# A change to a kernel

A Trainium2 kernel in Tile for eight cores. Each change is traced through the code before it is run; then its result is given, and at the end why.

## The inputs

From the reference program:

~~~python
kernel_name = 'mk_seq_postln_d1_jaxref_r8_4b2c8f'
~~~

The reference program's inputs, by name, type and shape, before any split over the cores:

~~~text
L0_attn_hidden: bfloat16 [4, 1024, 128]
L0_attn_norm1_w: bfloat16 [128]
L0_attn_norm2_w: bfloat16 [128]
L0_attn_g_wq: bfloat16 [128, 128]
L0_attn_g_kv_down: bfloat16 [128, 32]
L0_attn_g_k_up: bfloat16 [32, 32]
L0_attn_g_v_up: bfloat16 [32, 32]
L0_attn_g_wo: bfloat16 [128, 128]
L0_attn_l_wq: bfloat16 [128, 128]
L0_attn_l_wk: bfloat16 [128, 32]
L0_attn_l_wv: bfloat16 [128, 32]
L0_attn_l_wo: bfloat16 [128, 128]
L0_ffn_sg_w: bfloat16 [256, 128]
L0_ffn_su_w: bfloat16 [256, 128]
L0_ffn_sd_w: bfloat16 [128, 256]
L0_ffn_router_w: bfloat16 [8, 128]
L0_ffn_routing_bias: bfloat16 [8]
L0_ffn_wg: bfloat16 [8, 256, 128]
L0_ffn_wu: bfloat16 [8, 256, 128]
L0_ffn_wd: bfloat16 [8, 128, 256]
~~~

## The kernel

This version passes the check below.

~~~python
import numpy as np
import ml_dtypes
from concourse import mybir
import concourse.bass as bass
from concourse.replica_groups import get_hbm_peer
from concourse.libnrt import (
    PhysicalAddress,
    get_dma_mask_from_physical,
    logical_to_physical_core_id,
)
F32 = mybir.dt.float32
BF = mybir.dt.bfloat16
FH = mybir.dt.float16
I32 = mybir.dt.int32
A = mybir.ActivationFunctionType
Op = mybir.AluOpType
AX = mybir.AxisListType
Pool = mybir.EngineType.Pool
S, D, HD, NG, NKV = 1024, 128, 8, 4, 4
E_N, I_N = 8, 256
QK_EPS = 1e-6
LN_EPS = 1e-5
SCALE = 1.0 / np.sqrt(8.0).astype(np.float32)
SMAX = float(8.0 * SCALE)
NEG = -30000.0
def input_shard_spec():
    return {"L0_attn_hidden": (("core_a", "core_b"), None, None)}
def _consts():
    r = np.arange(128)
    g, kv, d = r // 32, (r // 8) % 4, r % 8
    c32 = np.arange(32)
    kl, k64, k32, q32 = r // 64, r % 64, r % 32, np.arange(32)
    b = {}
    b["ident"] = np.eye(128)
    b["tri"] = np.where(np.arange(64)[None, :] >= k64[:, None], 0.0, NEG)
    b["epsm"] = np.full((128, 128), 1e-6 / 128)
    b["onec"] = np.full((128, 1), 1.0 / 128)
    perm = np.zeros((128, 128))
    perm[kv * 32 + g * 8 + d, r] = 1.0
    b["perm"] = perm
    lo = np.where(q32[None, :] >= k32[:, None], 0.0, NEG)
    hi = np.where(q32[None, :] < k32[:, None], 0.0, NEG)
    b["lmask"] = np.concatenate([hi, lo, hi, lo, hi, lo, hi, lo], 1)
    h = {}
    h["dones"] = (kl[:, None] == ((c32 // 8) % 2)[None, :]).astype(float)
    h["lv"] = (r[:, None] // 32 == (c32 // 8)[None, :]).astype(float)
    f = {}
    f["blk8"] = (r[:, None] // 8 == r[None, :] // 8) / 8.0
    f["idf"] = np.eye(128)
    def rope(base, t, dd):
        inv = 1.0 / base ** (np.arange(0, 8, 2, dtype=np.float32) / np.float32(8))
        ang = t.astype(np.float32) * inv.astype(np.float32)[dd // 2][:, None]
        return np.cos(ang), np.sin(ang) * np.where(dd % 2 == 0, -1.0, 1.0)[:, None]
    tk = (256 * (r // 32))[:, None] + np.arange(256)[None, :]
    f["cosk"], f["sink"] = rope(np.float32(1e6), tk, d)
    f["kmask4"] = np.repeat((kv[:, None] == np.arange(4)[None, :]).astype(float), 32, axis=1)
    tq = np.broadcast_to(np.arange(S)[None, :], (128, S))
    cq, sq = rope(np.float32(1e6), tq, d)
    fq = {"cosq0": cq[:, :512], "sinq0": sq[:, :512], "cosq1": cq[:, 512:], "sinq1": sq[:, 512:]}
    hb_b, hb_h, hb_f = [], [], []
    for hb in range(2):
        hh, bb, ff = {}, {}, {}
        hh["vmask"] = ((c32 // 8)[None, :] == (2 * hb + kl)[:, None]).astype(float)
        for j in range(2):
            hh[f"sel{j}"] = (
                ((r % 32)[:, None] == (r % 32)[None, :]) & (kv[None, :] == 2 * hb + j)
            ).astype(float)
        lm0 = b["lmask"].copy()
        if hb == 0:
            lm0[:, :32] = NEG
        bb["lmask0"] = lm0
        cl, sl = [], []
        for u in range(4):
            t0 = 256 * u + 128 * hb
            t = np.concatenate([t0 + np.arange(128), t0 - 32 + np.arange(160)])
            t = np.broadcast_to(np.maximum(t, 0)[None, :], (128, 288))
            c_, s_ = rope(np.float32(1e4), t, d)
            cl.append(c_)
            sl.append(s_)
        ff["cosl"], ff["sinl"] = np.concatenate(cl, 1), np.concatenate(sl, 1)
        hb_b.append(bb)
        hb_h.append(hh)
        hb_f.append(ff)
    return b, h, f, fq, hb_b, hb_h, hb_f
def _pack(cols, dt):
    off, parts, o = {}, [], 0
    for k, v in cols.items():
        off[k] = (o, v.shape[1])
        o += v.shape[1]
        parts.append(np.asarray(v, np.float32))
    return off, np.concatenate(parts, 1).astype(dt)
def kernel(tc, ins, outs):
    nc = tc.nc
    V, ACT, PE, GP = nc.vector, nc.scalar, nc.tensor, nc.gpsimd
    x_d = ins["L0_attn_hidden"]
    out_d = outs[0]
    bf = ml_dtypes.bfloat16
    cb, ch, cf, cfq, hb_b, hb_h, hb_f = _consts()
    boff, bblob = _pack(cb, bf)
    hoff, hblob = _pack(ch, np.float16)
    foff, fblob = _pack(cf, np.float32)
    qoff, qblob = _pack(cfq, np.float32)
    tbo, tb0 = _pack(hb_b[0], bf)
    tho, th0 = _pack(hb_h[0], np.float16)
    tfo, tf0 = _pack(hb_f[0], np.float32)
    bblob_d = nc.inline_tensor(bblob, name="c_b")
    hblob_d = nc.inline_tensor(hblob, name="c_h")
    fblob_d = nc.inline_tensor(fblob, name="c_f")
    qblob_d = nc.inline_tensor(qblob, name="c_q")
    tb_d = nc.inline_tensor(np.stack([tb0, _pack(hb_b[1], bf)[1]]), name="c_tb")
    th_d = nc.inline_tensor(np.stack([th0, _pack(hb_h[1], np.float16)[1]]), name="c_th")
    tf_d = nc.inline_tensor(np.stack([tf0, _pack(hb_f[1], np.float32)[1]]), name="c_tf")
    oneh = np.zeros((8, 8, 128), np.float32)
    for e in range(8):
        oneh[e, e, :] = 1.0
    oneh_d = nc.inline_tensor(oneh.reshape(8, 1024).astype(bf), name="c_oneh")
    with (
        tc.sbuf_pool(name="cst", bufs=1) as cst,
        tc.sbuf_pool(name="big", bufs=1) as big,
        tc.sbuf_pool(name="wk", bufs=2) as wk,
        tc.sbuf_pool(name="pt", bufs=3) as ptp,
        tc.psum_pool(name="psc", bufs=2) as psc,
        tc.psum_pool(name="pod", bufs=1) as pod,
        tc.psum_pool(name="pwk", bufs=2) as pwk,
        tc.psum_pool(name="pls", bufs=1) as pls,
    ):
        hb = nc.sync.partition_id() % 2
        hbv = nc.vector.partition_id() % 2
        def load(eng, shape, dt, src, name):
            t = cst.tile(shape, dt, name=name)
            eng.dma_start(out=t[:], in_=src)
            return t
        xt = big.tile([128, 8, 128], BF, name="xt")
        xv = x_d.rearrange("o (t p) d -> p (o t) d", p=128)
        nc.sync.dma_start(out=xt[:, 0:4, :], in_=xv[:, 0:4, :])
        nc.scalar.dma_start(out=xt[:, 4:8, :], in_=xv[:, 4:8, :])
        sb = load(nc.sync, list(bblob.shape), BF, bblob_d[:, :], "sb")
        wq = load(nc.scalar, [128, 128], BF, ins["L0_attn_g_wq"][:, :], "wq")
        kvd = load(nc.gpsimd, [128, 32], BF, ins["L0_attn_g_kv_down"][:, :], "kvd")
        kvu = cst.tile([32, 64], BF, name="kvu")
        nc.scalar.dma_start(out=kvu[:, 0:32], in_=ins["L0_attn_g_k_up"][:, :])
        nc.scalar.dma_start(out=kvu[:, 32:64], in_=ins["L0_attn_g_v_up"][:, :])
        w1b = load(nc.gpsimd, [128, 1], BF, ins["L0_attn_norm1_w"].rearrange("(p o) -> p o", o=1), "w1b")
        sf = load(nc.sync, list(fblob.shape), F32, fblob_d[:, :], "sf")
        sth = load(nc.sync, list(th0.shape), FH, th_d[bass.ds(hb, 1), :, :].rearrange("o p c -> p (o c)"), "sth")
        sq_c = cst.tile([128, 2048], F32, name="sq_c")
        nc.sync.dma_start(out=sq_c[:, 0:1024], in_=qblob_d[:, 0:1024])
        sh = load(nc.scalar, list(hblob.shape), FH, hblob_d[:, :], "sh")
        nc.sync.dma_start(out=sq_c[:, 1024:2048], in_=qblob_d[:, 1024:2048])
        w2b = load(nc.gpsimd, [128, 1], BF, ins["L0_attn_norm2_w"].rearrange("(p o) -> p o", o=1), "w2b")
        wog = load(nc.sync, [128, 128], BF, ins["L0_attn_g_wo"][:, :], "wog")
        lwq = load(nc.sync, [128, 128], BF, ins["L0_attn_l_wq"][:, :], "lwq")
        lwkv = cst.tile([128, 64], BF, name="lwkv")
        nc.sync.dma_start(out=lwkv[:, 0:32], in_=ins["L0_attn_l_wk"][:, :])
        nc.sync.dma_start(out=lwkv[:, 32:64], in_=ins["L0_attn_l_wv"][:, :])
        wol = load(nc.sync, [128, 128], BF, ins["L0_attn_l_wo"][:, :], "wol")
        xo = big.tile([128, 4, 128], BF, name="xo")
        xs = x_d.rearrange("o (u b p) d -> (o b) p u d", b=2, p=128)
        nc.sync.dma_start(out=xo[:], in_=xs[bass.ds(hb, 1)].rearrange("o p u d -> (o p) u d"))
        xh = big.tile([32, 4, 128], BF, name="xh")
        x2d = x_d.rearrange("o t d -> (o t) d")
        nc.sync.dma_start(out=xh[:, 0, :], in_=x2d[bass.ds(hb * 96, 32), :])
        for u in range(1, 4):
            nc.sync.dma_start(out=xh[:, u, :], in_=x2d[bass.ds(hb * 128 + (256 * u - 32), 32), :])
        stb = load(nc.sync, list(tb0.shape), BF, tb_d[bass.ds(hb, 1), :, :].rearrange("o p c -> p (o c)"), "stb")
        stf = load(nc.sync, list(tf0.shape), F32, tf_d[bass.ds(hb, 1), :, :].rearrange("o p c -> p (o c)"), "stf")
        onehs = load(nc.sync, [8, 1024], BF, oneh_d[:, :], "onehs")
        rwb = load(nc.gpsimd, [128, 8], BF, ins["L0_ffn_router_w"].rearrange("e h -> h e"), "rwb")
        rbias_b = load(
            nc.gpsimd, [128, 8], BF, ins["L0_ffn_routing_bias"].rearrange("(o e) -> o e", o=1).to_broadcast([128, 8]), "rbb"
        )
        wgn = big.tile([128, 18, 128], BF, name="wgn")
        wun = big.tile([128, 18, 128], BF, name="wun")
        wdn = big.tile([128, 9, 256], BF, name="wdn")
        nc.sync.dma_start(out=wgn[:, 16:18, :], in_=ins["L0_ffn_sg_w"].rearrange("(c p) h -> p c h", p=128))
        nc.sync.dma_start(out=wun[:, 16:18, :], in_=ins["L0_ffn_su_w"].rearrange("(c p) h -> p c h", p=128))
        nc.sync.dma_start(out=wdn[:, 8, :], in_=ins["L0_ffn_sd_w"][:, :])
        nc.sync.dma_start(out=wgn[:, 0:16, :], in_=ins["L0_ffn_wg"].rearrange("e (c p) h -> p (e c) h", p=128))
        nc.sync.dma_start(out=wun[:, 0:16, :], in_=ins["L0_ffn_wu"].rearrange("e (c p) h -> p (e c) h", p=128))
        nc.sync.dma_start(out=wdn[:, 0:8, :], in_=ins["L0_ffn_wd"].rearrange("e h i -> h e i"))
        def mk(tile, off):
            def get(name):
                o, n = off[name]
                return tile[:, o : o + n]
            return get
        B, H, F, Q = mk(sb, boff), mk(sh, hoff), mk(sf, foff), mk(sq_c, qoff)
        TB, TH, TF = mk(stb, tbo), mk(sth, tho), mk(stf, tfo)
        ident = B("ident")
        idf = F("idf")
        bias = cst.tile([128, 6], F32, name="bias")
        for i, v in enumerate((QK_EPS, LN_EPS, -SMAX, 1e-12, 0.0)):
            V.memset(bias[:, i : i + 1], v)
        b_qk, b_ln, b_mx, b_e2, b_0 = (bias[:, i : i + 1] for i in range(5))
        ACT.preload_act_table_set("natural_log_exp_and_others")
        bz = cst.tile([128, 1], F32, name="bz")
        rbuf = [big.tile([128, 160], F32, name=f"rbuf{u}") for u in range(4)]
        gat = [big.tile([128, 8, 2, 128], BF, name=f"gat{i}") for i in range(2)]
        x2n = big.tile([128, 4, 128], F32, name="x2n")
        x2T = big.tile([128, 512], BF, name="x2T")
        xw = big.tile([128, 8, 512], BF, name="xw")
        wgT = big.tile([128, 18, 128], BF, name="wgT")
        wuT = big.tile([128, 18, 128], BF, name="wuT")
        wdT = big.tile([128, 18, 128], BF, name="wdT")
        def wps(shape, dt=F32):
            return pwk.tile(shape, dt, name="wps", tag="wps")
        xT = big.tile([128, 1024], BF, name="xT")
        sqx = big.tile([128, 1024], BF, name="sqx")
        for h in range(2):
            pT = wps([128, 512], BF)
            for t in range(4):
                PE.transpose(pT[:, t * 128 : (t + 1) * 128], xt[:, h * 4 + t, :], ident)
            sl = slice(h * 512, (h + 1) * 512)
            if h == 0:
                V.tensor_copy(xT[:, sl], pT[:])
            else:
                ACT.copy(xT[:, sl], pT[:])
            GP.tensor_tensor(sqx[:, sl], xT[:, sl], xT[:, sl], op=Op.mult)
        w1 = cst.tile([128, 1], F32, name="w1")
        V.tensor_copy(w1[:], w1b[:])
        pk = wps([32, 128], BF)
        PE.transpose(pk[:], kvd[:], ident)
        kvdT = cst.tile([32, 128], BF, name="kvdT")
        V.tensor_copy(kvdT[:], pk[:])
        pkv = wps([128, 64])
        PE.matmul(pkv[:], kvdT[:], kvu[:], start=True, stop=True)
        def swap(eng, t):
            a = t[:, 0, :].rearrange("p (a b) -> p a b", b=2)
            b = t[:, 1, :].rearrange("p (a b) -> p a b", b=2)
            eng.tensor_copy(b[:, :, 0:1], a[:, :, 1:2])
            eng.tensor_copy(b[:, :, 1:2], a[:, :, 0:1])
        def split(t, shape, nm):
            hi = cst.tile(shape, BF, name=nm + "h")
            lo = cst.tile(shape, BF, name=nm + "l")
            V.tensor_copy(hi[:], t[:])
            V.tensor_tensor(lo[:], t[:], hi[:], op=Op.subtract)
            return hi, lo
        kf = cst.tile([128, 3, 32], F32, name="kf")
        V.tensor_scalar(kf[:, 0, :], pkv[:, 0:32], w1[:], None, op0=Op.mult)
        V.tensor_scalar(kf[:, 2, :], pkv[:, 32:64], w1[:], None, op0=Op.mult)
        swap(V, kf)
        kfs = split(kf, [128, 3, 32], "kf")
        def perm_swap(wsrc, wsc, nm):
            t = cst.tile([128, 2, 128], F32, name=nm)
            V.tensor_scalar(
                t[:, 0, :].rearrange("p (g k d) -> p k g d", g=4, k=4),
                wsrc[:].rearrange("p (k g d) -> p k g d", k=4, g=4),
                wsc[:], None, op0=Op.mult,
            )
            swap(GP, t)
            return t
        qf = perm_swap(wq, w1, "qf")
        qfs = split(qf, [128, 2, 128], "qf")
        kps = wps([128, 2, 256])
        n = 0
        for i in range(2):
            for k in range(2):
                for c in range(4):
                    PE.matmul(
                        kps[32 * c : 32 * c + 32, k, :], kfs[i][:, k, :], xT[:, 256 * c : 256 * c + 256],
                        start=(i == 0 and k == 0), stop=(i == 1 and k == 1), tile_position=(0, 32 * c),
                    )
        ksq = wk.tile([128, 256], F32, name="ksq")
        ACT.activation(ksq[:], kps[:, 0, :], A.Square)
        kms = wps([128, 256])
        PE.matmul(kms[:], F("blk8"), ksq[:], start=True, stop=False)
        for c in range(4):
            PE.matmul(
                kms[32 * c : 32 * c + 32, :], B("epsm")[:, 0:32], sqx[:, 256 * c : 256 * c + 256],
                start=False, stop=True, tile_position=(0, 32 * c),
            )
        krs = wk.tile([128, 256], F32, name="krs")
        ACT.activation(krs[:], kms[:], A.Ln, bias=b_e2)
        ACT.activation(krs[:], krs[:], A.Exp, scale=-0.5)
        k1 = wk.tile([128, 256], F32, name="k1")
        k2 = wk.tile([128, 256], F32, name="k2")
        V.tensor_tensor(k1[:], kps[:, 0, :], F("cosk"), op=Op.mult)
        V.tensor_tensor(k2[:], kps[:, 1, :], F("sink"), op=Op.mult)
        V.tensor_tensor(k1[:], k1[:], k2[:], op=Op.add)
        khat = big.tile([128, 256], FH, name="khat")
        V.tensor_tensor(khat[:], k1[:], krs[:], op=Op.mult)
        kbd = big.tile([128, 16, 2, 64], FH, name="kbd")
        def kspread(c, eng):
            p = wps([128, 2, 256])
            for kl in range(2):
                r = slice(32 * c, 32 * c + 32)
                PE.matmul(
                    p[:, kl, :], TH(f"sel{kl}")[r, :], khat[r, :], start=(kl == 0), stop=(kl == 1), tile_position=(32 * c, 0)
                )
            o = kbd[:, 4 * c : 4 * c + 4, :, :].rearrange("p j l k -> p l j k")
            i = p[:].rearrange("p l (j k) -> p l j k", k=64)
            if eng is ACT:
                ACT.copy(o, i)
            else:
                eng.tensor_copy(o, i)
        qh = big.tile([128, 1024], FH, name="qh")
        def qchain(h):
            sl = slice(h * 512, (h + 1) * 512)
            pq = psc.tile([128, 2, 512], F32, name="scps", tag="scps")
            for k in range(2):
                for i in range(2):
                    PE.matmul(pq[:, k, :], qfs[i][:, k, :], xT[:, sl], start=(i == 0), stop=(i == 1))
            sq = wk.tile([128, 512], F32, name="sq")
            ACT.activation(sq[:], pq[:, 0, :], A.Square)
            ms = wps([128, 512])
            PE.matmul(ms[:], F("blk8"), sq[:], start=True, stop=False)
            PE.matmul(ms[:], B("epsm"), sqx[:, sl], start=False, stop=True)
            rs = wk.tile([128, 512], F32, name="rs")
            ACT.activation(rs[:], ms[:], A.Ln, bias=b_e2)
            ACT.activation(rs[:], rs[:], A.Exp, scale=-0.5)
            t1 = wk.tile([128, 512], F32, name="t1")
            t2 = wk.tile([128, 512], F32, name="t2")
            V.tensor_tensor(t1[:], pq[:, 0, :], Q(f"cosq{h}"), op=Op.mult)
            V.tensor_tensor(t2[:], pq[:, 1, :], Q(f"sinq{h}"), op=Op.mult)
            V.tensor_tensor(t1[:], t1[:], t2[:], op=Op.add)
            V.tensor_tensor(qh[:, sl], t1[:], rs[:], op=Op.mult)
        vbd = big.tile([128, 16, 32], FH, name="vbd")
        def vchain():
            rp = wps([128, 16])
            for kl in range(2):
                for j in range(16):
                    PE.matmul(
                        rp[64 * kl : 64 * kl + 64, j : j + 1], sqx[:, 64 * j : 64 * j + 64], B("onec"),
                        start=(j == 0), stop=(j == 15), tile_position=(0, 64 * kl),
                    )
            rv = wk.tile([128, 16], F32, name="rv")
            ACT.activation(rv[:], rp[:], A.Ln, bias=b_qk)
            ACT.activation(rv[:], rv[:], A.Exp, scale=-0.5)
            pv = wps([128, 16, 32])
            for kl in range(2):
                for j in range(16):
                    for i in range(2):
                        PE.matmul(
                            pv[64 * kl : 64 * kl + 64, j, :], xT[:, 64 * j : 64 * j + 64], kfs[i][:, 2, :],
                            start=(j == 0 and i == 0), stop=(j == 15 and i == 1), tile_position=(0, 64 * kl),
                        )
            vt = wk.tile([128, 16, 32], F32, name="vt")
            V.tensor_tensor(vt[:], pv[:], rv[:, :, None].to_broadcast([128, 16, 32]), op=Op.mult)
            V.tensor_tensor(vbd[:], vt[:], TH("vmask")[:, None, :].to_broadcast([128, 16, 32]), op=Op.mult)
        qchain(0)
        kspread(0, V)
        vchain()
        for g_ in gat:
            GP.memset(g_[:].rearrange("p a b c -> p (a b c)").bitcast(F32), 0.0)
        with tc.collective(
            replica_groups=[list(range(8))], shared_outs=[b[:] for b in rbuf] + [g_[:] for g_ in gat], sems=6
        ) as cc:
            oTu = [big.tile([128, 288], F32, name=f"oTu{u}") for u in range(4)]
            V.memset(oTu[0][:, 0:32], 0.0)
            def attention(u):
                od = pod.tile([128, 2, 256], F32, name="od", tag="od")
                q0 = 256 * u
                nk = 4 * u + 4
                for j0 in range(0, nk, 2):
                    offs = []
                    c = 0
                    for j in (j0, j0 + 1):
                        lo = max(0, 64 * j - q0)
                        offs.append((j, lo, c, 256 - lo))
                        c += 256 - lo
                    diag = 64 * j0 >= q0
                    for gp in range(2):
                        sp = psc.tile([128, 2, 512], F32, name="scps", tag="scps")
                        for m, (j, lo, co, n) in enumerate(offs):
                            for gi in range(2):
                                g = gp * 2 + gi
                                r = slice(32 * g, 32 * g + 32)
                                PE.matmul(
                                    sp[:, gi, co : co + n], kbd[r, j, :, :], qh[r, q0 + lo : q0 + 256],
                                    start=(m == 0), stop=(m == 1 and not diag), tile_position=(32 * g, 0),
                                )
                        if diag:
                            for m, (j, lo, co, n) in enumerate(offs):
                                for gi in range(2):
                                    PE.matmul(sp[:, gi, co : co + 64], ident, B("tri"), start=False, stop=(m == 1))
                        p = ptp.tile([128, 2, 512], FH, name="p", tag="p")
                        ACT.activation(p[:, :, 0:c], sp[:, :, 0:c], A.Exp, scale=float(SCALE), bias=b_mx)
                        for (j, lo, co, n) in offs:
                            for gi in range(2):
                                g = gp * 2 + gi
                                g2 = (g + 2) % 4
                                fl = dict(start=(j == 0 and gp == 0), stop=(j == nk - 1 and gp == 1))
                                PE.matmul(
                                    od[32 * g : 32 * g + 32, 0, lo:256], vbd[:, j, :], p[:, gi, co : co + n],
                                    tile_position=(0, 32 * g), **fl,
                                )
                                PE.matmul(
                                    od[32 * g2 : 32 * g2 + 32, 1, lo:256], H("dones"), p[:, gi, co : co + n],
                                    tile_position=(0, 32 * g2), **fl,
                                )
                rc = wk.tile([128, 256], F32, name="rc")
                ACT.activation(rc[:], od[:, 1, :], A.Ln, bias=b_0)
                ACT.activation(rc[:], rc[:], A.Exp, scale=-1.0)
                V.tensor_tensor(oTu[u][0:64, 32:288], od[0:64, 0, :], rc[64:128, :], op=Op.mult)
                V.tensor_tensor(oTu[u][64:128, 32:288], od[64:128, 0, :], rc[0:64, :], op=Op.mult)
                if u > 0:
                    GP.tensor_copy(oTu[u][:, 0:32], oTu[u - 1][:, 256:288])
                for arm in tc.SwitchCoreId([Pool], n=128):
                    peer = get_hbm_peer(arm.pa)
                    ph = 1 - (arm.logical % 2)
                    cc.remote_dma(
                        rbuf[u][:], oTu[u][:, 128 * ph : 128 * ph + 160], remote_sem=cc.sems[u],
                        pid=peer.peer_pid, routing_id=peer.peer_routing_id, dma_engine_mask=peer.peer_dma_mask,
                    )
                cc.wait_inc(cc.sems[u], 16, acquire=[rbuf[u][:]])
            def local(u):
                om = wk.tile([128, 160], F32, name="om")
                V.tensor_tensor(om[:], oTu[u][:, bass.ds(hbv * 128, 160)], rbuf[u][:], op=Op.add)
                x1 = wps([128, 160])
                PE.matmul(x1[:], wogp[:], om[:], start=True, stop=False)
                PE.matmul(x1[:, 32:160], xo[:, u, :], ident, start=False, stop=False)
                PE.matmul(x1[:, 0:32], xh[:, u, :], ident[0:32, 0:32], start=False, stop=True)
                x1f = wk.tile([128, 160], F32, name="x1f")
                V.tensor_copy(x1f[:], x1[:])
                sx1 = wk.tile([128, 160], BF, name="sx1")
                ACT.activation(sx1[:], x1[:], A.Square)
                qa = wps([128, 288])
                PE.matmul(qa[:, 0:128], lqf[:, 0, :], x1f[:, 32:160], start=True, stop=False)
                PE.matmul(qa[:, 128:288], lkf[:, 0, :], x1f[:], start=False, stop=True)
                qb = wps([128, 288])
                PE.matmul(qb[:, 0:128], lqf[:, 1, :], x1f[:, 32:160], start=True, stop=False)
                PE.matmul(qb[:, 128:288], lkf[:, 1, :], x1f[:], start=False, stop=True)
                cosl = TF("cosl").rearrange("p (u t) -> p u t", u=4)[:, u, :]
                sinl = TF("sinl").rearrange("p (u t) -> p u t", u=4)[:, u, :]
                a1 = wk.tile([128, 288], F32, name="a1")
                a2 = wk.tile([128, 288], F32, name="a2")
                sq2 = wk.tile([128, 288], F32, name="sq2")
                ACT.activation(sq2[:], qa[:], A.Square)
                V.tensor_tensor(a1[:], qa[:], cosl, op=Op.mult)
                V.tensor_tensor(a2[:], qb[:], sinl, op=Op.mult)
                ms2 = wps([128, 288])
                PE.matmul(ms2[:], F("blk8"), sq2[:], start=True, stop=False)
                PE.matmul(ms2[:, 0:128], B("epsm"), sx1[:, 32:160], start=False, stop=False)
                PE.matmul(ms2[:, 128:288], B("epsm"), sx1[:], start=False, stop=True)
                rs2 = wk.tile([128, 288], F32, name="rs2")
                ACT.activation(rs2[:], ms2[:], A.Ln, bias=b_e2)
                ACT.activation(rs2[:], rs2[:], A.Exp, scale=-0.5)
                GP.tensor_tensor(a1[:], a1[:], a2[:], op=Op.add)
                qk = wk.tile([128, 288], F32, name="qk")
                V.tensor_tensor(qk[:], a1[:], rs2[:], op=Op.mult)
                lkb = wk.tile([128, 5, 4, 32], F32, name="lkb")
                km = F("kmask4").rearrange("p (v k) -> p v k", v=4)
                V.tensor_tensor(
                    lkb[:],
                    qk[:, 128:288].rearrange("p (b k) -> p b k", k=32)[:, :, None, :].to_broadcast([128, 5, 4, 32]),
                    km[:, None, :, :].to_broadcast([128, 5, 4, 32]),
                    op=Op.mult,
                )
                pr_ = wps([128, 5, 33])
                for kv_ in range(4):
                    for kb in range(5):
                        PE.matmul(
                            pr_[32 * kv_ : 32 * kv_ + 32, kb, 0:32], x1f[:, 32 * kb : 32 * kb + 32], lvf[:],
                            start=(kb == 0), stop=False, tile_position=(0, 32 * kv_),
                        )
                        PE.matmul(
                            pr_[32 * kv_ : 32 * kv_ + 32, kb, 32:33], sx1[:, 32 * kb : 32 * kb + 32], B("onec"),
                            start=False, stop=(kb == 4), tile_position=(0, 32 * kv_),
                        )
                rl = wk.tile([128, 5], F32, name="rl")
                ACT.activation(rl[:], pr_[:, :, 32], A.Ln, bias=b_qk)
                ACT.activation(rl[:], rl[:], A.Exp, scale=-0.5)
                lvt = wk.tile([128, 5, 32], F32, name="lvt")
                V.tensor_tensor(lvt[:], pr_[:, :, 0:32], rl[:, :, None].to_broadcast([128, 5, 32]), op=Op.mult)
                lvb = wk.tile([128, 5, 32], FH, name="lvb")
                V.tensor_tensor(lvb[:], lvt[:], H("lv")[:, None, :].to_broadcast([128, 5, 32]), op=Op.mult)
                segs = [(0, 0, 32, 0)] + [(kb, 32 * (kb - 1), 64, 32 + 64 * (kb - 1)) for kb in (1, 2, 3)] + [(4, 96, 32, 224)]
                lm = TB("lmask0") if u == 0 else B("lmask")
                lod = wps([128, 2, 128])
                for g in range(4):
                    g2 = (g + 2) % 4
                    sp = pls.tile([128, 256], F32, name="lsp", tag="lsp")
                    PE.matmul(sp[:], ident, lm, start=True, stop=False)
                    r = slice(32 * g, 32 * g + 32)
                    for (kb, qs, n, co) in segs:
                        PE.matmul(
                            sp[:, co : co + n], lkb[r, kb, :, :], qk[r, qs : qs + n],
                            start=False, stop=(kb == 4), tile_position=(32 * g, 0),
                        )
                    p = ptp.tile([128, 256], FH, name="lp", tag="lp")
                    ACT.activation(p[:], sp[:], A.Exp, scale=float(SCALE), bias=b_mx)
                    for ph in range(2):
                        for qb_ in range(4):
                            kb = qb_ + 1 if ph == 0 else qb_
                            co = (32 + 64 * (kb - 1)) if ph == 0 else (0 if kb == 0 else 64 * kb)
                            fl = dict(
                                start=(ph == 0 and qb_ == 0 and g < 2), stop=(ph == 1 and qb_ == 3 and g >= 2)
                            )
                            PE.matmul(
                                lod[32 * g : 32 * g + 32, 0, 32 * qb_ : 32 * qb_ + 32], lvb[:, kb, :],
                                p[:, co : co + 32], tile_position=(0, 32 * g), **fl,
                            )
                            PE.matmul(
                                lod[32 * g2 : 32 * g2 + 32, 1, 32 * qb_ : 32 * qb_ + 32], H("lv"),
                                p[:, co : co + 32], tile_position=(0, 32 * g2), **fl,
                            )
                lrc = wk.tile([128, 128], F32, name="lrc")
                ACT.activation(lrc[:], lod[:, 1, :], A.Ln, bias=b_0)
                ACT.activation(lrc[:], lrc[:], A.Exp, scale=-1.0)
                ol = wk.tile([128, 128], F32, name="ol")
                V.tensor_tensor(ol[0:64, :], lod[0:64, 0, :], lrc[64:128, :], op=Op.mult)
                V.tensor_tensor(ol[64:128, :], lod[64:128, 0, :], lrc[0:64, :], op=Op.mult)
                yp = wps([128, 128])
                PE.matmul(yp[:], om[:, 32:160], wogp[:], start=True, stop=False)
                PE.matmul(yp[:], ol[:], wolp[:], start=False, stop=True)
                y = wk.tile([128, 128], F32, name="y")
                V.scalar_tensor_tensor(y[:], xo[:, u, :], 2.0, yp[:], op0=Op.mult, op1=Op.add)
                st = wk.tile([128, 6], F32, name="st")
                mv = wk.tile([128, 2], F32, name="mv")
                V.bn_stats(st[:], y[:])
                V.bn_aggr(mv[:], st[:])
                rr = wk.tile([128, 1], F32, name="rr")
                ACT.activation(rr[:], mv[:, 1:2], A.Ln, bias=b_ln)
                ACT.activation(rr[:], rr[:], A.Exp, scale=-0.5)
                V.tensor_scalar(x2n[:, u, :], y[:], mv[:, 0:1], rr[:], op0=Op.subtract, op1=Op.mult)
                xTp = wps([128, 128])
                PE.transpose(xTp[:], x2n[:, u, :], idf)
                xTf = wk.tile([128, 128], F32, name="xTf")
                V.tensor_copy(xTf[:], xTp[:])
                us = slice(128 * u, 128 * u + 128)
                GP.tensor_copy(x2T[:, us], xTf[:])
                lg = wps([128, 8])
                PE.matmul(lg[:], xTf[:], rwf[:], start=True, stop=True)
                pr = wk.tile([128, 8], F32, name="pr")
                V.tensor_tensor(pr[:], lg[:], rbias[:], op=Op.add)
                ACT.activation(pr[:], pr[:], A.Exp, scale=-1.0)
                V.tensor_scalar(pr[:], pr[:], 1.0, None, op0=Op.add)
                V.reciprocal(pr[:], pr[:])
                if u == 3:
                    V.tensor_scalar(bz[:], pr[:, 0:1], 0.0, None, op0=Op.mult)
                m8 = wk.tile([128, 8], F32, name="m8")
                V.max(m8[:], pr[:])
                sm = wk.tile([128, 1], F32, name="sm")
                V.tensor_tensor(sm[:], m8[:, 0:1], m8[:, 1:2], op=Op.add)
                V.reciprocal(sm[:], sm[:])
                V.memset(m8[:, 2:8], -1.0)
                z = wk.tile([128, 8], F32, name="z")
                V.match_replace(z[:], m8[:], pr[:], 0.0)
                V.tensor_tensor(z[:], pr[:], z[:], op=Op.subtract)
                V.tensor_scalar(z[:], z[:], sm[:], None, op0=Op.mult)
                wT = wps([8, 128])
                PE.transpose(wT[:], z[:], idf)
                Wt = wk.tile([8, 128], BF, name="Wt")
                V.tensor_copy(Wt[:], wT[:])
                for e0 in (0, 4):
                    wb = wps([128, 4, 128])
                    for e in range(4):
                        PE.matmul(
                            wb[:, e, :], onehs[:, (e0 + e) * 128 : (e0 + e + 1) * 128], Wt[:], start=(e == 0), stop=(e == 3)
                        )
                    V.tensor_tensor(
                        xw[:, e0 : e0 + 4, us], wb[:], x2T[:, None, us].to_broadcast([128, 4, 128]), op=Op.mult
                    )
            wjobs = []
            for k0 in range(0, 18, 4):
                for dst, src in ((wgT, 0), (wuT, 1), (wdT, 2)):
                    wjobs.append((dst, src, list(range(k0, min(k0 + 4, 18)))))
            def wtrans(njobs):
                for _ in range(njobs):
                    if not wjobs:
                        return
                    dst, si, ks = wjobs.pop(0)
                    pt_ = wps([128, 512], BF)
                    for m, k in enumerate(ks):
                        src = (wgn[:, k, :], wun[:, k, :], wdn[:, k // 2, (k % 2) * 128 : (k % 2) * 128 + 128])[si]
                        PE.transpose(pt_[:, m * 128 : (m + 1) * 128], src, ident)
                    V.tensor_copy(
                        dst[:, ks[0] : ks[0] + len(ks), :].rearrange("p a b -> p (a b)"), pt_[:, 0 : 128 * len(ks)]
                    )
            attention(0)
            kspread(1, V)
            w2 = cst.tile([128, 1], F32, name="w2")
            V.tensor_copy(w2[:], w2b[:])
            lqf = perm_swap(lwq, w2, "lqf")
            lkf = cst.tile([128, 2, 128], F32, name="lkf")
            for g in range(4):
                V.tensor_scalar(lkf[:, 0, 32 * g : 32 * g + 32], lwkv[:, 0:32], w2[:], None, op0=Op.mult)
            swap(GP, lkf)
            lvf = cst.tile([128, 32], F32, name="lvf")
            V.tensor_scalar(lvf[:], lwkv[:, 32:64], w2[:], None, op0=Op.mult)
            wop = []
            for nm, w in (("wogp", wog), ("wolp", wol)):
                pp = wps([128, 128])
                PE.matmul(pp[:], B("perm"), w[:], start=True, stop=True)
                t = cst.tile([128, 128], F32, name=nm)
                V.tensor_copy(t[:], pp[:])
                wop.append(t)
            wogp, wolp = wop
            rwf = cst.tile([128, 8], F32, name="rwf")
            V.tensor_copy(rwf[:], rwb[:])
            rbias = cst.tile([128, 8], F32, name="rbias")
            V.tensor_copy(rbias[:], rbias_b[:])
            attention(1)
            qchain(1)
            kspread(2, V)
            local(0)
            attention(2)
            kspread(3, V)
            wtrans(5)
            local(1)
            attention(3)
            wtrans(5)
            local(2)
            wtrans(5)
            local(3)
            outb = [big.tile([128, 2, 128], BF, name=f"outb{i}") for i in range(2)]
            def moe(i):
                ts = slice(256 * i, 256 * i + 256)
                yps = pod.tile([128, 2, 128], F32, name="od", tag="od")
                for n, e in enumerate([8] + list(range(8))):
                    gu = psc.tile([128, 2, 2, 256], F32, name="scps", tag="scps")
                    xu = xw[:, e, ts] if e < 8 else x2T[:, ts]
                    for ic in range(2):
                        PE.matmul(gu[:, 0, ic, :], wgT[:, 2 * e + ic, :], x2T[:, ts], start=(ic == 0), stop=(ic == 1))
                    for ic in range(2):
                        PE.matmul(gu[:, 1, ic, :], wuT[:, 2 * e + ic, :], xu, start=(ic == 0), stop=(ic == 1))
                    sl_ = wk.tile([128, 2, 256], BF, name="sl_")
                    ACT.activation(sl_[:], gu[:, 0, :, :], A.Silu, bias=bz[:])
                    h_ = wk.tile([128, 2, 256], BF, name="h_")
                    V.tensor_tensor(h_[:], sl_[:], gu[:, 1, :, :], op=Op.mult)
                    for ic in range(2):
                        for tb in range(2):
                            PE.matmul(
                                yps[:, tb, :], h_[:, ic, tb * 128 : tb * 128 + 128], wdT[:, 2 * e + ic, :],
                                start=(n == 0 and ic == 0 and tb == 0), stop=(n == 8 and ic == 1 and tb == 1),
                            )
                zf = wk.tile([128, 2, 128], F32, name="zf")
                V.tensor_tensor(zf[:], x2n[:, 2 * i : 2 * i + 2, :], yps[:], op=Op.add)
                st4 = wk.tile([128, 2, 6], F32, name="st4")
                mv4 = wk.tile([128, 2, 2], F32, name="mv4")
                for u in range(2):
                    V.bn_stats(st4[:, u, :], zf[:, u, :])
                    V.bn_aggr(mv4[:, u, :], st4[:, u, :])
                ve = wk.tile([128, 2], F32, name="ve")
                V.tensor_scalar(ve[:], mv4[:, :, 1], LN_EPS, None, op0=Op.add)
                r4 = wk.tile([128, 2], F32, name="r4")
                V.tensor_scalar(r4[:].bitcast(I32), ve[:].bitcast(I32), 1, None, op0=Op.arith_shift_right)
                V.tensor_tensor(r4[:].bitcast(I32), magic[:].bitcast(I32), r4[:].bitcast(I32), op=Op.subtract)
                tn = wk.tile([128, 2], F32, name="tn")
                for _ in range(3):
                    V.tensor_tensor(tn[:], r4[:], r4[:], op=Op.mult)
                    V.tensor_tensor(tn[:], tn[:], ve[:], op=Op.mult)
                    V.tensor_scalar(tn[:], tn[:], -0.5, 1.5, op0=Op.mult, op1=Op.add)
                    V.tensor_tensor(r4[:], r4[:], tn[:], op=Op.mult)
                for u in range(2):
                    V.tensor_scalar(
                        outb[i][:, u, :], zf[:, u, :], mv4[:, u, 0:1], r4[:, u : u + 1], op0=Op.subtract, op1=Op.mult
                    )
                for arm in tc.SwitchCoreId([Pool], n=128):
                    r = arm.logical % 8
                    base = arm.logical - r
                    if r != 0:
                        dst = PhysicalAddress.from_phys(logical_to_physical_core_id(base, 0))
                        m = get_dma_mask_from_physical(arm.pa.phys, dst.phys)
                        cc.remote_dma(
                            gat[i][:, r, :, :], outb[i][:], remote_sem=cc.sems[4 + i],
                            pid=dst.pnc, routing_id=dst.rid, dma_engine_mask=m,
                        )
                    else:
                        tot = 0
                        for s_ in range(1, 8):
                            src = logical_to_physical_core_id(base + s_, 0)
                            tot += bin(get_dma_mask_from_physical(src, arm.pa.phys)).count("1")
                        cc.wait_inc(cc.sems[4 + i], tot, acquire=[gat[i][:]])
            magic = cst.tile([128, 2], F32, name="magic")
            V.memset(magic[:].bitcast(I32), 0x5F3759DF)
            moe(0)
            moe(1)
        ov = out_d.rearrange("b (i u h p) d -> i h p b u d", i=2, h=2, p=128)
        for i in range(2):
            nc.sync.dma_start(out=ov[i, 0][:, 0, :, :], in_=outb[i][:])
            for b in range(4):
                for h in range(2):
                    if b == 0 and h == 0:
                        continue
                    eng = (nc.sync, nc.scalar)[(2 * b + h) % 2]
                    eng.dma_start(out=ov[i, h][:, b, :, :], in_=gat[i][:, 2 * b + h, :, :])
~~~

## The check

Each version is built for the chip and then run in the instruction-level simulator with its race detector on. The run must end, and the outputs must be finite and agree with the reference within bounds. A version can fail by a data race, a semaphore race, a deadlock, NaN or inf, wrong values, a read of memory that it has not written, or a refusal by the build. The simulator fills memory that was never written with NaN and refuses most reads of bytes that still belong to an earlier tile. Tile gives a tile its slot at its first write; tiles of one tag take their slots in the order in which the code first writes them, while other ready work may be reordered; a deadlock over slots is found when the kernel is built.

## Change 1, to the kernel above

~~~diff
--- before.py
+++ after.py
@@ -53,7 +53,7 @@
         return np.cos(ang), np.sin(ang) * np.where(dd % 2 == 0, -1.0, 1.0)[:, None]
     tk = (256 * (r // 32))[:, None] + np.arange(256)[None, :]
     f["cosk"], f["sink"] = rope(np.float32(1e6), tk, d)
-    f["kmask4"] = np.repeat((kv[:, None] == np.arange(4)[None, :]).astype(float), 32, axis=1)
+    h["kmask4"] = np.repeat((kv[:, None] == np.arange(4)[None, :]).astype(float), 32, axis=1)
     tq = np.broadcast_to(np.arange(S)[None, :], (128, S))
     cq, sq = rope(np.float32(1e6), tq, d)
     fq = {"cosq0": cq[:, :512], "sinq0": sq[:, :512], "cosq1": cq[:, 512:], "sinq1": sq[:, 512:]}
@@ -193,7 +193,7 @@
         b_qk, b_ln, b_mx, b_e2, b_0 = (bias[:, i : i + 1] for i in range(5))
         ACT.preload_act_table_set("natural_log_exp_and_others")
         bz = cst.tile([128, 1], F32, name="bz")
-        rbuf = [big.tile([128, 160], F32, name=f"rbuf{u}") for u in range(4)]
+        rbuf = [big.tile([128, 2, 160], BF, name=f"rbuf{u}") for u in range(4)]
         gat = [big.tile([128, 8, 2, 128], BF, name=f"gat{i}") for i in range(2)]
         x2n = big.tile([128, 4, 128], F32, name="x2n")
         x2T = big.tile([128, 512], BF, name="x2T")
@@ -344,8 +344,8 @@
         with tc.collective(
             replica_groups=[list(range(8))], shared_outs=[b[:] for b in rbuf] + [g_[:] for g_ in gat], sems=6
         ) as cc:
-            oTu = [big.tile([128, 288], F32, name=f"oTu{u}") for u in range(4)]
-            V.memset(oTu[0][:, 0:32], 0.0)
+            oTu = [big.tile([128, 2, 2, 160], BF, name=f"oTu{u}") for u in range(4)]
+            V.memset(oTu[0][:, 0, :, 0:32], 0.0)
             def attention(u):
                 od = pod.tile([128, 2, 256], F32, name="od", tag="od")
                 q0 = 256 * u
@@ -388,37 +388,53 @@
                                     tile_position=(0, 32 * g2), **fl,
                                 )
                 rc = wk.tile([128, 256], F32, name="rc")
+                nm = wk.tile([128, 256], F32, name="nm")
                 ACT.activation(rc[:], od[:, 1, :], A.Ln, bias=b_0)
+                V.tensor_copy(nm[:], od[:, 0, :])
                 ACT.activation(rc[:], rc[:], A.Exp, scale=-1.0)
-                V.tensor_tensor(oTu[u][0:64, 32:288], od[0:64, 0, :], rc[64:128, :], op=Op.mult)
-                V.tensor_tensor(oTu[u][64:128, 32:288], od[64:128, 0, :], rc[0:64, :], op=Op.mult)
+                of = wk.tile([128, 256], F32, name="of")
+                V.tensor_tensor(of[0:64, :], nm[0:64, :], rc[64:128, :], op=Op.mult)
+                V.tensor_tensor(of[64:128, :], nm[64:128, :], rc[0:64, :], op=Op.mult)
+                of2 = of[:].rearrange("p (h t) -> p h t", h=2)
+                V.tensor_copy(oTu[u][:, :, 0, 32:160], of2)
+                V.tensor_tensor(oTu[u][:, :, 1, 32:160], of2, oTu[u][:, :, 0, 32:160], op=Op.subtract)
+                GP.tensor_copy(oTu[u][:, 1, :, 0:32], oTu[u][:, 0, :, 128:160])
                 if u > 0:
-                    GP.tensor_copy(oTu[u][:, 0:32], oTu[u - 1][:, 256:288])
+                    GP.tensor_copy(oTu[u][:, 0, :, 0:32], oTu[u - 1][:, 1, :, 128:160])
                 for arm in tc.SwitchCoreId([Pool], n=128):
                     peer = get_hbm_peer(arm.pa)
                     ph = 1 - (arm.logical % 2)
                     cc.remote_dma(
-                        rbuf[u][:], oTu[u][:, 128 * ph : 128 * ph + 160], remote_sem=cc.sems[u],
+                        rbuf[u][:], oTu[u][:, ph, :, :], remote_sem=cc.sems[u],
                         pid=peer.peer_pid, routing_id=peer.peer_routing_id, dma_engine_mask=peer.peer_dma_mask,
                     )
                 cc.wait_inc(cc.sems[u], 16, acquire=[rbuf[u][:]])
             def local(u):
-                om = wk.tile([128, 160], F32, name="om")
-                V.tensor_tensor(om[:], oTu[u][:, bass.ds(hbv * 128, 160)], rbuf[u][:], op=Op.add)
+                om = wk.tile([128, 2, 160], BF, name="om")
+                V.tensor_tensor(
+                    om[:], oTu[u][:, bass.ds(hbv, 1), :, :].rearrange("p o a b -> p (o a) b"), rbuf[u][:], op=Op.add
+                )
                 x1 = wps([128, 160])
-                PE.matmul(x1[:], wogp[:], om[:], start=True, stop=False)
+                PE.matmul(x1[:], wogp[:], om[:, 0, :], start=True, stop=False)
+                PE.matmul(x1[:], wogp[:], om[:, 1, :], start=False, stop=False)
                 PE.matmul(x1[:, 32:160], xo[:, u, :], ident, start=False, stop=False)
                 PE.matmul(x1[:, 0:32], xh[:, u, :], ident[0:32, 0:32], start=False, stop=True)
-                x1f = wk.tile([128, 160], F32, name="x1f")
-                V.tensor_copy(x1f[:], x1[:])
+                x1h = wk.tile([128, 160], BF, name="x1h")
+                x1l = wk.tile([128, 160], BF, name="x1l")
                 sx1 = wk.tile([128, 160], BF, name="sx1")
+                V.tensor_copy(x1h[:], x1[:])
+                V.tensor_tensor(x1l[:], x1[:], x1h[:], op=Op.subtract)
                 ACT.activation(sx1[:], x1[:], A.Square)
-                qa = wps([128, 288])
-                PE.matmul(qa[:, 0:128], lqf[:, 0, :], x1f[:, 32:160], start=True, stop=False)
-                PE.matmul(qa[:, 128:288], lkf[:, 0, :], x1f[:], start=False, stop=True)
-                qb = wps([128, 288])
-                PE.matmul(qb[:, 0:128], lqf[:, 1, :], x1f[:, 32:160], start=True, stop=False)
-                PE.matmul(qb[:, 128:288], lkf[:, 1, :], x1f[:], start=False, stop=True)
+                def proj(k):
+                    q = wps([128, 288])
+                    m = 0
+                    for (w_, t0, c0, c1) in ((lqs, 32, 0, 128), (lks, 0, 128, 288)):
+                        for (wi, xx) in ((0, x1h), (1, x1h), (0, x1l)):
+                            PE.matmul(q[:, c0:c1], w_[wi][:, k, :], xx[:, t0:160], start=(m == 0), stop=(m == 5))
+                            m += 1
+                    return q
+                qa = proj(0)
+                qb = proj(1)
                 cosl = TF("cosl").rearrange("p (u t) -> p u t", u=4)[:, u, :]
                 sinl = TF("sinl").rearrange("p (u t) -> p u t", u=4)[:, u, :]
                 a1 = wk.tile([128, 288], F32, name="a1")
@@ -435,10 +451,10 @@
                 ACT.activation(rs2[:], ms2[:], A.Ln, bias=b_e2)
                 ACT.activation(rs2[:], rs2[:], A.Exp, scale=-0.5)
                 GP.tensor_tensor(a1[:], a1[:], a2[:], op=Op.add)
-                qk = wk.tile([128, 288], F32, name="qk")
+                qk = wk.tile([128, 288], FH, name="qk")
                 V.tensor_tensor(qk[:], a1[:], rs2[:], op=Op.mult)
-                lkb = wk.tile([128, 5, 4, 32], F32, name="lkb")
-                km = F("kmask4").rearrange("p (v k) -> p v k", v=4)
+                lkb = wk.tile([128, 5, 4, 32], FH, name="lkb")
+                km = H("kmask4").rearrange("p (v k) -> p v k", v=4)
                 V.tensor_tensor(
                     lkb[:],
                     qk[:, 128:288].rearrange("p (b k) -> p b k", k=32)[:, :, None, :].to_broadcast([128, 5, 4, 32]),
@@ -448,10 +464,11 @@
                 pr_ = wps([128, 5, 33])
                 for kv_ in range(4):
                     for kb in range(5):
-                        PE.matmul(
-                            pr_[32 * kv_ : 32 * kv_ + 32, kb, 0:32], x1f[:, 32 * kb : 32 * kb + 32], lvf[:],
-                            start=(kb == 0), stop=False, tile_position=(0, 32 * kv_),
-                        )
+                        for m, (xx, wi) in enumerate(((x1h, 0), (x1h, 1), (x1l, 0))):
+                            PE.matmul(
+                                pr_[32 * kv_ : 32 * kv_ + 32, kb, 0:32], xx[:, 32 * kb : 32 * kb + 32], lvs[wi][:],
+                                start=(kb == 0 and m == 0), stop=False, tile_position=(0, 32 * kv_),
+                            )
                         PE.matmul(
                             pr_[32 * kv_ : 32 * kv_ + 32, kb, 32:33], sx1[:, 32 * kb : 32 * kb + 32], B("onec"),
                             start=False, stop=(kb == 4), tile_position=(0, 32 * kv_),
@@ -499,9 +516,14 @@
                 ol = wk.tile([128, 128], F32, name="ol")
                 V.tensor_tensor(ol[0:64, :], lod[0:64, 0, :], lrc[64:128, :], op=Op.mult)
                 V.tensor_tensor(ol[64:128, :], lod[64:128, 0, :], lrc[0:64, :], op=Op.mult)
+                olh = wk.tile([128, 2, 128], BF, name="olh")
+                V.tensor_copy(olh[:, 0, :], ol[:])
+                V.tensor_tensor(olh[:, 1, :], ol[:], olh[:, 0, :], op=Op.subtract)
                 yp = wps([128, 128])
-                PE.matmul(yp[:], om[:, 32:160], wogp[:], start=True, stop=False)
-                PE.matmul(yp[:], ol[:], wolp[:], start=False, stop=True)
+                for i in range(2):
+                    PE.matmul(yp[:], om[:, i, 32:160], wogp[:], start=(i == 0), stop=False)
+                for i in range(2):
+                    PE.matmul(yp[:], olh[:, i, :], wolp[:], start=False, stop=(i == 1))
                 y = wk.tile([128, 128], F32, name="y")
                 V.scalar_tensor_tensor(y[:], xo[:, u, :], 2.0, yp[:], op0=Op.mult, op1=Op.add)
                 st = wk.tile([128, 6], F32, name="st")
@@ -570,18 +592,20 @@
             kspread(1, V)
             w2 = cst.tile([128, 1], F32, name="w2")
             V.tensor_copy(w2[:], w2b[:])
-            lqf = perm_swap(lwq, w2, "lqf")
+            lqs = split(perm_swap(lwq, w2, "lqf"), [128, 2, 128], "lqs")
             lkf = cst.tile([128, 2, 128], F32, name="lkf")
             for g in range(4):
                 V.tensor_scalar(lkf[:, 0, 32 * g : 32 * g + 32], lwkv[:, 0:32], w2[:], None, op0=Op.mult)
             swap(GP, lkf)
+            lks = split(lkf, [128, 2, 128], "lks")
             lvf = cst.tile([128, 32], F32, name="lvf")
             V.tensor_scalar(lvf[:], lwkv[:, 32:64], w2[:], None, op0=Op.mult)
+            lvs = split(lvf, [128, 32], "lvs")
             wop = []
             for nm, w in (("wogp", wog), ("wolp", wol)):
                 pp = wps([128, 128])
                 PE.matmul(pp[:], B("perm"), w[:], start=True, stop=True)
-                t = cst.tile([128, 128], F32, name=nm)
+                t = cst.tile([128, 128], BF, name=nm)
                 V.tensor_copy(t[:], pp[:])
                 wop.append(t)
             wogp, wolp = wop
~~~

### Trace

1. The hunks in order.
 - `kmask4` moves from dict `f` (F32 blob) to `h` (fp16 blob).
 - `rbuf[u]` becomes `[128, 2, 160]` BF, which is 640 B per partition as before.
 - `oTu[u]` becomes `[128, 2, 2, 160]` BF (half, hi/lo, token), 1280 B against 1152 B; the memset covers `[:, 0, :, 0:32]`.
 - The tail of `attention` gains SBUF tiles `nm` and `of`, then the hi/lo writes, the halo copies and a new remote source.
 - `local` gets BF `om`, `x1h`/`x1l`, a `proj` helper, FH `qk` and `lkb`, three-term `pr_` products and `olh`.
 - Setup gets `lqs`, `lks`, `lvs`, and BF `wogp`/`wolp`.

2. Mask. Is `H("kmask4")` packed before use? `_pack(ch, np.float16)` sizes the blob, and `sh` is loaded with `list(hblob.shape)`, so the name and width (128 columns) follow. The values 0 and 1 are exact in fp16. No `F("kmask4")` remains.

3. Halo columns. The old layout was 32 halo columns followed by 256 tokens; half 1 was columns 128:288, so its halo was tokens 96..127. In the new layout those tokens sit at half 0, columns 32+96 = 128 to 160. `GP.tensor_copy(oTu[u][:, 1, :, 0:32], oTu[u][:, 0, :, 128:160])` copies exactly these, hi and lo. For u=1..3 the half 0 halo is tokens 224..255 of the previous block, at half 1 columns 128:160. For u=0 the memset fills both parts. All 640 elements per partition are written before the send.

4. Exchange. `oTu[u][:, ph, :, :]` and `rbuf[u][:]` are both [128, 2, 160] BF, 640 contiguous bytes per partition over 128 partitions, the same bytes as before. Mask, semaphore and `wait_inc(cc.sems[u], 16, ...)` are untouched. The send reads `oTu[u]` after the GpSimd and VectorE writes through tile dependencies, and Tile emits the semaphores for these.

5. Does a bf16 add of hi parts lose precision? `vmask` is nonzero only for kv = 2*hb+kl, so each row of the attention output is nonzero on one core of the pair. The other term is 0, so `om` is exact for both hi and lo. The dynamic read `oTu[u][:, bass.ds(hbv, 1), :, :]` merges an o of size 1 with a of step 160, giving [128, 2, 160], which matches `rbuf`.

6. The new normalisation:
 `V.tensor_copy(nm[:], od[:, 0, :])`
 `V.tensor_tensor(of[0:64, :], nm[0:64, :], rc[64:128, :], op=Op.mult)`
 `V.tensor_tensor(of[64:128, :], nm[64:128, :], rc[0:64, :], op=Op.mult)`
 Formerly the first operand was `od`, in PSUM, so each instruction had one SBUF input. Both `nm` and `rc` now come from `wk`, an `sbuf_pool`. The first instruction reads SBUF from partitions 0 and 64 (quadrants 0 and 2), the second from 64 and 0. Are these operands legal? The Trainium skill's page "VectorE: DVE Perf Modes" says that the compiler back end compares the start partitions of the SBUF inputs of `tensor_tensor`, among other instructions, and refuses the instruction (NCC_IBIR297) when they differ. Starts 0 and 64 differ, on all four calls of `attention`.

7. Could something exempt this pair? Tile makes the later VectorE instructions that can hang with such a one wait for it. That covers the run-time hang, which on trn2 needs a later instruction whose second read shares a quadrant with this one's. It leaves the start partitions as written, so the operand check still sees 0 against 64. The only exemption that page names concerns a pointer scalar in PSUM in other opcodes, and neither operand here is a scalar. Whether this build's path runs that check is not printed; this is the remaining doubt.

8. The similar pair in `local`, `ol[0:64, :]` from `lod[0:64, 0, :]` and `lrc[64:128, :]`, still has `lod` in PSUM (`wps`), so it has one SBUF input. The subtraction into `oTu` takes two SBUF inputs that both start at partition 0. The fault is confined to the two `of` lines.

9. `proj`: the first matmul starts the bank on columns 0:128; m=1,2 accumulate there. m=3 writes 128:288 with cleared bits and overwrites; m=4,5 add, with stop at 5. Moving widths are 128 (32:160) and 160 (`t0` 0). `x1`'s three readers are all coded before `qb` takes its `wps` slot of two. No reuse cycle appears.

10. `pr_`: start holds only at kb=0, m=0 per 32-partition quadrant. Later kb columns find clear bits on first write, then add; column 32 of each kb finds clear bits on its one write. `yp`: four matmuls, start at the first, stop at the last, all operands BF. `qk`/`lkb` are both FH and are paired in the score matmul.

11. Names. `x1f` and the old uses of `lqf`, `lkf`, `lvf` as matmul operands are gone. `lqs`, `lks`, `lvs` are built before `local(0)` is called. `split` makes `lqsh`, `lqsl`, `lksh` and so on, all distinct. `nm` inside `attention` is local to that function.

12. Values. `wogp` and `wolp` are permutations of BF weights, so BF holds them exactly. The hi/lo splits keep about 16 bits. fp16 `qk` puts roughly 2^-11 relative error on local scores, the precision that `qh` and `kbd` already have. SBUF growth is a few KiB at most: `nm` and `of` add 4 KiB over two buffers, and `lkb` and `qk` give back about 3.6 KiB.

13. Weighing. Layout, exchange, accumulation flags and names close. The one fault found is certain on any schedule, because it lies in operands fixed at build time: two SBUF inputs of a `tensor_tensor` that start at partitions 0 and 64. It would be met before any simulation. The forecast is a refusal by the build, tempered by the fact that Tile has handling for such instructions, which may mean that they are accepted here.

Verdict before the run: the build refuses it (chance of passing: 36 in 100).

### Result

The version passed the check.

## Why change 1 passed

A near version was refused by the build:

~~~text
AssertionError: expected contiguous dims after the partition dim: ap=[[576, 128], [288, 2], [1, 160]]
~~~

From that version to this one (the hunks that bear on the fault; 2 others are left out):

~~~diff
--- before.py
+++ after.py
@@ -345,6 +345,6 @@
             replica_groups=[list(range(8))], shared_outs=[b[:] for b in rbuf] + [g_[:] for g_ in gat], sems=6
         ) as cc:
-            oTu = [big.tile([128, 2, 288], BF, name=f"oTu{u}") for u in range(4)]
-            V.memset(oTu[0][:, :, 0:32], 0.0)
+            oTu = [big.tile([128, 2, 2, 160], BF, name=f"oTu{u}") for u in range(4)]
+            V.memset(oTu[0][:, 0, :, 0:32], 0.0)
             def attention(u):
                 od = pod.tile([128, 2, 256], F32, name="od", tag="od")
@@ -396,13 +396,15 @@
                 V.tensor_tensor(of[0:64, :], nm[0:64, :], rc[64:128, :], op=Op.mult)
                 V.tensor_tensor(of[64:128, :], nm[64:128, :], rc[0:64, :], op=Op.mult)
-                V.tensor_copy(oTu[u][:, 0, 32:288], of[:])
-                V.tensor_tensor(oTu[u][:, 1, 32:288], of[:], oTu[u][:, 0, 32:288], op=Op.subtract)
+                of2 = of[:].rearrange("p (h t) -> p h t", h=2)
+                V.tensor_copy(oTu[u][:, :, 0, 32:160], of2)
+                V.tensor_tensor(oTu[u][:, :, 1, 32:160], of2, oTu[u][:, :, 0, 32:160], op=Op.subtract)
+                GP.tensor_copy(oTu[u][:, 1, :, 0:32], oTu[u][:, 0, :, 128:160])
                 if u > 0:
-                    GP.tensor_copy(oTu[u][:, :, 0:32], oTu[u - 1][:, :, 256:288])
+                    GP.tensor_copy(oTu[u][:, 0, :, 0:32], oTu[u - 1][:, 1, :, 128:160])
                 for arm in tc.SwitchCoreId([Pool], n=128):
                     peer = get_hbm_peer(arm.pa)
                     ph = 1 - (arm.logical % 2)
                     cc.remote_dma(
-                        rbuf[u][:], oTu[u][:, :, 128 * ph : 128 * ph + 160], remote_sem=cc.sems[u],
+                        rbuf[u][:], oTu[u][:, ph, :, :], remote_sem=cc.sems[u],
                         pid=peer.peer_pid, routing_id=peer.peer_routing_id, dma_engine_mask=peer.peer_dma_mask,
                     )
~~~

The easiest place to break was the send. `oTu[u][:, ph, :, :]` is now a source with a hi/lo dimension, and the builder asserts contiguous dims after the partition dim.

In the near version the tile was `[128, 2, 288]` and the source `oTu[u][:, :, 128 * ph : 128 * ph + 160]`. Its pattern is exactly the message's `[[576, 128], [288, 2], [1, 160]]`: two runs of 160 elements, 288 apart, so a gap of 128 elements remains. The rule comes from the message.

Here `big.tile([128, 2, 2, 160], BF, ...)` puts the half outermost. Selecting `ph` leaves [640, 128], [160, 2], [1, 160]: 320 elements, or 640 B, in one run per partition, the size of `rbuf[u]`.

The price is that half 1's halo must exist as its own copy. `GP.tensor_copy(oTu[u][:, 1, :, 0:32], oTu[u][:, 0, :, 128:160])` writes it from tokens 96 to 127, and the `u - 1` copy, or the memset for u=0, fills half 0's. All 640 elements are written before the send.

The sum in bf16 loses nothing, because `vmask` leaves each row nonzero on only one core of the pair.

On a chip. No chip run of this version is shown, and a pass in the simulator leaves that open.

The trace in hindsight. Step 13 went wrong. Step 6 gives the two start partitions and the rule correctly, but step 8 already calls the pair a fault. Step 13 then took the compiler back end's NCC_IBIR297, as the Trainium skill states it for `tensor_tensor` inputs with different start partitions, for a certain refusal by this check. Yet `nm[0:64, :]` with `rc[64:128, :]` built and ran. Step 7 named the doubt, that no printed line shows this path running that comparison, and step 13 still called the fault certain. Tile's stated handling, making later VectorE instructions wait, suggests that such an instruction can be built; that leaned towards a pass, without settling it for this `tensor_tensor` pair. The result shows that this check did not refuse the two lines.

Step 4 noted "640 contiguous bytes per partition", the fact that mattered, but as a size match, without asking whether the send requires it. Step 12's space figures hold: `nm` and `of` add 4096 B, and `lkb` and `qk` give back 2 × (1280 + 576) = 3712 B. It did not add up the other tiles, but with `oTu`, `olh`, the three splits, `wogp`, `wolp` and `kmask4` the net growth is 3328 B per partition, within its few KiB.

To carry over. When the source of a `cc.remote_dma` gains a dimension, write out its [step, count] pairs after the partition dim and check that they form one contiguous run. Before forecasting a refusal from a compiler back end's operand rule, check that the build in question applies it.
